# A change to a kernel

A Trainium2 kernel in raw Bass. Each change is traced through the code before it is run; then its result is given, and at the end why.

## The inputs

From the reference program:

~~~python
kernel_name = 'mk_perceiver_d1_seqx_r4_4cc269'
~~~

The reference program's inputs, by name, type and shape:

~~~text
x: float32 [8, 64, 512]
ctx_2048: float32 [8, 1601, 512]
L0_xattn_ln_w: float32 [512]
L0_xattn_ln_b: float32 [512]
L0_xattn_wq: float32 [2048, 512]
L0_xattn_wq_scale: float32 []
L0_xattn_q_in_scale: float32 [512]
L0_xattn_wqx: float32 [2048, 512]
L0_xattn_wqx_scale: float32 []
L0_xattn_qx_in_scale: float32 [512]
L0_xattn_wk: float32 [1024, 512]
L0_xattn_wk_scale: float32 []
L0_xattn_k_in_scale: float32 [512]
L0_xattn_wv: float32 [1024, 512]
L0_xattn_wv_scale: float32 []
L0_xattn_v_in_scale: float32 [512]
L0_xattn_w_kv_x: float32 [2048, 512]
L0_xattn_qln_w: float32 [128]
L0_xattn_qln_b: float32 [128]
L0_xattn_kln_w: float32 [128]
L0_xattn_kln_b: float32 [128]
L0_xattn_qxln_w: float32 [128]
L0_xattn_qxln_b: float32 [128]
L0_xattn_kxln_w: float32 [128]
L0_xattn_kxln_b: float32 [128]
L0_xattn_wproj: float32 [512, 4096]
L0_xattn_proj_w_scale: float32 []
L0_xattn_proj_in_scale: float32 []
L0_xattn_proj_smooth: float32 [4096]
L0_attn_w_qkv: float32 [512, 8192]
L0_attn_w_z: float32 [512, 4096]
L0_attn_w_b: float32 [512, 32]
L0_attn_w_a: float32 [512, 32]
L0_attn_conv_w: float32 [8192, 4]
L0_attn_dt_bias: float32 [32]
L0_attn_a_log: float32 [32]
L0_attn_norm_w: float32 [128]
L0_attn_w_out: float32 [4096, 512]
L0_ffn_gate_w: float32 [8, 512]
L0_ffn_w1: float32 [8, 1024, 512]
L0_ffn_w2: float32 [8, 512, 1024]
L0_ffn_w3: float32 [8, 1024, 512]
~~~

## The kernel

This version passes the check below. Parts that the changes do not touch are left out, as marked.

~~~python
import numpy as np
import concourse.bass as bass
from concourse import mybir
from contextlib import ExitStack
fp32 = mybir.dt.float32
f32r = mybir.dt.float32r
bf16 = mybir.dt.bfloat16
u16 = mybir.dt.uint16
ALU = mybir.AluOpType
ACT = mybir.ActivationFunctionType
AX = mybir.AxisListType
NB, SC, D = 8, 1601, 512
NEG = -1.0e30
VEC = {"ln_w": 0, "ln_b": 4, "s_q": 8, "s_qx": 12, "s_k": 16, "s_v": 20, "qln_w": 24, "qln_b": 25,
       "kln_w": 26, "kln_b": 27, "qxln_w": 28, "qxln_b": 29, "kxln_w": 30, "kxln_b": 31,
       "smooth": 32, "conv": 64, "norm_w": 320}
NVEC = 321
ROW = {"dt_bias": 0, "a_log": 32, "wq": 64, "wqx": 65, "wk": 66, "wv": 67, "pin": 68, "pw": 69}
NROW = 134
KIND = (0, 0, 0, 0, 1, 1, 1, 1, 2, 2, 3, 3)
NBLK = 15
ROWW = 528
TILES = [(128 * i, 128) for i in range(12)] + [(1536, 65)]
SCALE = 1.0 / float(np.sqrt(128.0))
class Steps:
    def __init__(self, sem):
        self.sem, self.n = sem, 0
# ... lines 28 to 33 left out
        self.sem, self.base = sem, base
    def at(self, n):
        return self.sem, self.base + n
def program(nc, x_in, vec_in, row_in, const_in, wattn_in, wk_in, wv_in, ctxt_in, ctxr_in, ctxn_in, wproj_in,
            wqkv_in, wz_in, wba_in, wout_in, gate_in, route_in, spare_in, moe_in, out):
    top = ExitStack()
    with top:
        def sem(name):
            return top.enter_context(nc.semaphore(name))
        def sems(name, n):
            return [sem(f"{name}{i}") for i in range(n)]
        def stack_sb(stack):
            return lambda name, shape, dt=fp32: stack.enter_context(nc.sbuf_tensor(name, shape, dt))
        def dram(name, shape):
            return nc.dram_tensor(name, shape, fp32, kind="Internal").ap()
# ... lines 49 to 60 left out
        ident, ubd = (cst[:, i, :] for i in range(2))
# ... lines 62 to 70 left out
        ps = top.enter_context(nc.psum_tensor("ps", [128, 4096], fp32))
        def bank(i, n=1):
            return ps[:, 512 * i:512 * (i + n)]
        def three(pe, dst, lh, ll, rh, rl, first, last):
            pe.matmul(dst, lh, rh, start=first, stop=False)
            pe.matmul(dst, lh, rl, start=False, stop=False)
            return pe.matmul(dst, ll, rh, start=False, stop=last)
        dv_step, ac_step, pe_step = sem("dv_step"), sem("ac_step"), sem("pe_step")
        vs, cs, ts = Steps(dv_step), Steps(ac_step), Steps(pe_step)
# ... lines 80 to 116 left out
        proj = sem("proj")
        hn_var, hn_rs, hn_nm = sem("hn_var"), sem("hn_rs"), sem("hn_nm")
        hn_ac, hn_dv = sem("hn_ac"), sem("hn_dv")
        turned, heads_out, vv_out = sem("turned"), sem("heads_out"), sem("vv_out")
# ... lines 121 to 356 left out
        sb2 = stack_sb(s2)
# ... lines 358 to 362 left out
        cnh = sb2("cnh", [128, 13, 512], f32r)
        cnl = sb2("cnl", [128, 13, 512], f32r)
        pth = sb2("pth", [128, 13, 128], f32r)
        ptl = sb2("ptl", [128, 13, 128], f32r)
        kf = sb2("kf", [128, 8, SC])
        qb = sb2("qb", [128, 8, 128])
        pr = sb2("pr", [128, 2, SC])
        cnr = pr[:, 1, 0:1024].rearrange("p (a n) -> p a n", a=2)
        pc = sb2("pc", [128, 512])
        xo = sb2("xo", [128, 2, 128])
        kn = pr[:, 0, 0:1024].rearrange("p (g d) -> p g d", g=8)
        kn0 = sb2("kn0", [128, 8, 128])
        sm = sb2("sm", [128, 8])
        mx, nb, rsum, rinv = (sm[:, 2 * k:2 * k + 2] for k in range(4))
        s2.close()
        s12.close()
        d_wv, d_qb = sem("d_wv"), sem("d_qb")
# ... lines 380 to 384 left out
        ct_high, ct_low, cn_high, cn_low = sem("ct_high"), sem("ct_low"), sem("cn_high"), sem("cn_low")
# ... lines 386 to 411 left out
        S = bank(0, 4).rearrange("p (g q t) -> p g q t", g=8, q=4)[:, :, 0:4:3, :]
# ... lines 413 to 468 left out
        def split_ctxt_dv(dv, n):
            w = TILES[n % 13][1]
            dv.wait_ge(ct_high, n + 1)
            dv.tensor_tensor(ctl[:, n % 2, :, 0:w], ctr[:, n % 3, :, 0:w], cth[:, n % 2, :, 0:w].bitcast(fp32),
                             ALU.subtract).then_inc(ct_low, 1)
        def split_ctxt_ac(ac, n):
            w = TILES[n % 13][1]
            ac.wait_ge(d_ct[n % 3], 16 * (n // 3 + 1))
            if n >= 2:
                ac.wait_ge(kx_done, n - 1)
            ac.activation(cth[:, n % 2, :, 0:w], ctr[:, n % 3, :, 0:w], ACT.Copy).then_inc(ct_high, 1)
# ... lines 480 to 517 left out
                    split_ctxt_ac(ac, 1)
        kx_done, kx_var, kx_rs, kx_nm = sem("kx_done"), sem("kx_var"), sem("kx_rs"), sem("kx_nm")
        kn_ac, kn_dv, k_turned, k_out = sem("kn_ac"), sem("kn_dv"), sem("k_turned"), sem("k_out")
        scored, neg_max, p_exp, p_turned = sem("scored"), sem("neg_max"), sem("p_exp"), sem("p_turned")
        p_high, p_low, pv_done, pc_out = sem("p_high"), sem("p_low"), sem("pv_done"), sem("pc_out")
        pc_turned, pcT_out, xo_done, xo_out = sem("pc_turned"), sem("pcT_out"), sem("xo_done"), sem("xo_out")
        KSET = [(0, 2, 6)[(i + 2) % 3] for i in range(13)]
        def ctxn_load(sp, n):
            b, i = divmod(n, 13)
            o, w = TILES[i]
            if n >= 2:
                sp.wait_ge(cn_low, n - 1)
            if b > 0 and i < 2:
                sp.wait_ge(p_turned, 32 * b)
            sp.dma_start(cnr[0:w, n % 2, :], ctxn_in[b, o:o + w, :]).then_inc(d_cn[n % 2], 16)
        def qb_load(sp, b):
            if b > 0:
                sp.wait_ge(scored, 16 * b)
            sp.dma_start(qb[:, :, :].rearrange("p g (h s) -> p g h s", h=2), qx_d[b]).then_inc(d_qb, 16)
        def xo_store(sp, b, g):
            sp.wait_ge(xo_out, 8 * b + g + 1)
            sp.dma_start(cat_d[16 + 2 * g:18 + 2 * g, :, 64 * b:64 * b + 64].rearrange("c p s -> p c s"),
                         xo[:, g % 2, :].rearrange("p (c s) -> p c s", c=2)).then_inc(d_xo[g % 2], 16)
        def s3_sp(sp):
# ... lines 542 to 555 left out
            for b in range(NB):
# ... lines 557 to 569 left out
                for g in range(8):
# ... lines 571 to 584 left out
                    if b == 7 and g == 7:
                        sp.wait_ge(pv_done, 64)
                        pw_load(sp, 2)
                        pw_load(sp, 3)
                    if g > 0:
                        xo_store(sp, b, g - 1)
        def kx_pe(pe, n, parts=(0, 1)):
            b, i = divmod(n, 13)
            w, s = TILES[i][1], n % 2
            if parts[0] == 0:
                pe.wait_ge(ct_low, n + 1)
                if n == 0:
                    pe.wait_ge(wk_low, 4)
                    pe.wait_ge(self_co[1], 4)
                elif i == 0:
                    pe.wait_ge(kn_ac, n)
                    pe.wait_ge(kn_dv, n)
                elif i in (1, 2):
                    if b == 0:
                        pe.wait_ge(self_sub, 4)
                    else:
                        pe.wait_ge(p_exp, 8 * b)
                elif i == 3 and b > 0:
                    pe.wait_ge(xo_out, 8 * b)
                else:
                    pe.wait_ge(kn_ac, n - 2)
                    pe.wait_ge(kn_dv, n - 2)
            for part in parts:
                for c in range(4):
                    f = three(pe, bank(KSET[i] + part)[0:w, :], cth[:, s, c, 0:w], ctl[:, s, c, 0:w],
                              wkh[:, c, 512 * part:512 * part + 512], wkl[:, c, 512 * part:512 * part + 512], c == 0, c == 3)
            if parts[-1] == 1:
                f.then_inc(kx_done, 1)
        def kx_turn_pe(pe, n):
            b, i = divmod(n, 13)
            w = TILES[i][1]
            src = kn if i else kn0
            pe.wait_ge(kn_ac, n + 1)
            pe.wait_ge(kn_dv, n + 1)
            for p in range(2):
                if n == 0:
                    pe.wait_ge(self_co[0], 4)
                elif i == 0:
                    pe.wait_ge(p_low, 32 * b - 1 + p)
                else:
                    pe.wait_ge(k_out, 2 * (n - 1) + p + 1)
                for g in range(4):
                    f = pe.transpose(bank(4 + p)[:, 128 * g:128 * g + w], src[0:w, 4 * p + g, :], ident[0:w, 0:w])
                f.then_inc(k_turned, 1)
        def score_pe(pe, b, g, w):
            m = 8 * b + g
            if w == 0:
                if g == 0:
                    pe.wait_ge(d_qb, 16 * (b + 1))
                    pe.wait_ge(kn_ac, 13 * b + 11)
                    pe.wait_ge(kn_dv, 13 * b + 11)
                else:
                    pe.wait_ge(p_exp, m)
            if w == 2 and g == 0:
                pe.wait_ge(kn_ac, 13 * b + 12)
                pe.wait_ge(kn_dv, 13 * b + 12)
            if g == 0:
                pe.wait_ge(k_out, 2 * (13 * b + min(4 * w + 3, 12)) + 2)
            o, width = 512 * w, min(512, SC - 512 * w)
            f = pe.matmul(ps[:, o:o + width], qb[:, g, :], kf[:, g, o:o + width], start=True, stop=True)
            if w >= 2:
                f.then_inc(scored, 1)
        def p_turn_pe(pe, b, g, parts):
            m, s = 8 * b + g, g % 2
            for w in parts:
                if w == 0:
                    pe.wait_ge(p_exp, m + 1)
                if w >= 2:
                    pe.wait_ge(p_low, 4 * m + w - 1)
                elif g > 0:
                    pe.wait_ge(p_low, 4 * (m - 1) + w + 3)
                else:
                    pe.wait_ge(k_out, 2 * (13 * b + 12) + w + 1)
                for i in range(4 * w, min(4 * w + 4, 13)):
                    o, n = TILES[i]
                    f = pe.transpose(bank(4 + w % 2)[0:n, 128 * (i % 4):128 * (i % 4) + 128], pr[:, s, o:o + n], ident)
                f.then_inc(p_turned, 1)
        def pv_pe(pe, b, g):
            m = 8 * b + g
            if m > 0:
                pe.wait_ge(pc_out, m)
            for i in range(13):
                w = TILES[i][1]
                if g == 0:
                    pe.wait_ge(cn_low, 13 * b + i + 1)
                if i % 4 == 0:
                    pe.wait_ge(p_low, 4 * m + i // 4 + 1)
                f = three(pe, bank(6), pth[0:w, i, :], ptl[0:w, i, :], cnh[0:w, i, :], cnl[0:w, i, :], i == 0, i == 12)
            f.then_inc(pv_done, 1)
        def pc_turn_pe(pe, m):
            pe.wait_ge(pc_out, m + 1)
            if m > 0:
                pe.wait_ge(xo_out, m)
            for c in range(4):
                f = pe.transpose(bank(7)[:, 128 * c:128 * c + 128], pc[:, 128 * c:128 * c + 128], ident)
            f.then_inc(pc_turned, 1)
        def xo_pe(pe, m):
            g = m % 8
            pe.wait_ge(pcT_out, m + 1)
            if m == 0:
                pe.wait_ge(d_wv, 32)
            for c in range(4):
                f = pe.matmul(bank(7)[:, 0:128], wv[:, c, 128 * g:128 * g + 128], pcT[:, c, :], start=c == 0, stop=c == 3)
            f.then_inc(xo_done, 1)
        def s3_pe(pe):
            kx_pe(pe, 0)
            for b in range(NB):
# ... lines 697 to 702 left out
                        xo_pe(pe, 8 * b - 1)
                    if i > 1:
                        kx_turn_pe(pe, n - 2)
                score_pe(pe, b, 0, 0)
                score_pe(pe, b, 0, 1)
                kx_turn_pe(pe, 13 * b + 11)
                score_pe(pe, b, 0, 2)
                kx_turn_pe(pe, 13 * b + 12)
                if b + 1 < NB:
                    kx_pe(pe, 13 * b + 13, (0,))
                score_pe(pe, b, 0, 3)
                if b + 1 < NB:
                    kx_pe(pe, 13 * b + 13, (1,))
                for g in range(8):
                    m = 8 * b + g
                    p_turn_pe(pe, b, g, (0, 1))
                    if g + 1 < 8:
                        for w in range(4):
                            score_pe(pe, b, g + 1, w)
                    p_turn_pe(pe, b, g, (2, 3))
                    if g == 0:
                        last = 13 * b + (14 if b + 1 < NB else 13)
                        pe.wait_ge(kn_ac, last)
                        pe.wait_ge(kn_dv, last)
                    else:
                        pc_turn_pe(pe, m - 1)
                    pv_pe(pe, b, g)
                    if g > 0:
                        xo_pe(pe, m - 1)
        def kx_stats_dv(dv, n):
            b, i = divmod(n, 13)
            w, s = TILES[i][1], i % 4
            src = bank(KSET[i], 2)[0:w, :]
            dv.wait_ge(kx_done, n + 1)
            for g in range(8):
                t = vs(dv.bn_stats(bns[0:w, s, g, :], src[:, 128 * g:128 * g + 128]))
            dv.wait_ge(dv_step, t)
            for g in range(8):
                t = vs(dv.bn_aggr(mv[0:w, s, g, :], bns[0:w, s, g, :]))
            dv.wait_ge(dv_step, t)
            dv.tensor_scalar(nv[0:w, s, :], mv[0:w, s, :, 1], 1e-5, None, ALU.add).then_inc(kx_var, 1)
        def kn_free(eng, n):
            b, i = divmod(n, 13)
            if i == 0 and b > 0:
                eng.wait_ge(k_turned, 2 * (n - 13) + 2)
            elif i == 1 and b > 0:
                eng.wait_ge(k_turned, 2 * (n - 2) + 2)
                eng.wait_ge(p_turned, 32 * b - 4)
            elif i > 1:
                eng.wait_ge(k_turned, 2 * (n - 1) + 2)
        def kx_norm_dv(dv, n):
            b, i = divmod(n, 13)
            w, s = TILES[i][1], i % 4
            src = bank(KSET[i], 2)[0:w, :]
            dst = kn if i else kn0
            dv.wait_ge(kx_rs, n + 1)
            dv.scalar_tensor_tensor(nmr[0:w, s, :], mv[0:w, s, :, 0], -1.0, rs[0:w, s, :],
                                    ALU.mult, ALU.mult).then_inc(kx_nm, 1)
            kn_free(dv, n)
            for g in range(4, 8):
                f = dv.tensor_scalar(dst[0:w, g, :], src[:, 128 * g:128 * g + 128], mv[0:w, s, g, 0:1],
                                     rs[0:w, s, g:g + 1], ALU.subtract, ALU.mult)
            f.then_inc(kn_dv, 1)
        def split_ctxn_dv(dv, n):
            i = n % 13
            w = TILES[i][1]
            dv.wait_ge(cn_high, n + 1)
            dv.tensor_tensor(cnl[0:w, i, :], cnr[0:w, n % 2, :], cnh[0:w, i, :].bitcast(fp32),
                             ALU.subtract).then_inc(cn_low, 1)
        def softmax_dv(dv, b, g):
            m, s = 8 * b + g, g % 2
            dv.wait_ge(scored, 2 * m + 2)
            t = vs(dv.tensor_reduce(mx[:, s:s + 1], ps[:, 0:SC], AX.X, ALU.max))
            dv.wait_ge(dv_step, t)
            dv.tensor_scalar(nb[:, s:s + 1], mx[:, s:s + 1], -SCALE, None, ALU.mult).then_inc(neg_max, 1)
        def rinv_dv(dv, b, g):
            s = g % 2
            dv.wait_ge(p_exp, 8 * b + g + 1)
            return vs(dv.reciprocal(rinv[:, s:s + 1], rsum[:, s:s + 1]))
        def p_low_dv(dv, b, g, parts):
            m = 8 * b + g
            for w in parts:
                n = 65 if w == 3 else 128
                q = min(4, 13 - 4 * w)
                src = bank(4 + w % 2)[0:n, 0:128 * q].rearrange("p (i q) -> p i q", i=q)
                dv.wait_ge(p_high, 4 * m + w + 1)
                dv.tensor_tensor(ptl[0:n, 4 * w:4 * w + q, :], src, pth[0:n, 4 * w:4 * w + q, :].bitcast(fp32),
                                 ALU.subtract).then_inc(p_low, 1)
        def s3_dv(dv):
            kx_stats_dv(dv, 0)
            for c in range(2):
                dv.wait_ge(d_co[c], 64)
            for c in range(4):
                dv.wait_ge(d_qx[c], 64)
            dv.wait_ge(self_o, 8)
            split_ctxt_dv(dv, 2)
            kx_norm_dv(dv, 0)
            for b in range(NB):
                for i in range(1, 13):
                    n = 13 * b + i
                    if i > 1:
                        kx_stats_dv(dv, n - 1)
                    if i > 2:
                        kx_norm_dv(dv, n - 2)
                    split_ctxn_dv(dv, n - 1)
                    if i + 2 < 13 or (i == 11 and b + 1 < NB):
                        split_ctxt_dv(dv, n + 2)
                kx_stats_dv(dv, 13 * b + 12)
                kx_norm_dv(dv, 13 * b + 11)
                kx_norm_dv(dv, 13 * b + 12)
                dv.wait_ge(scored, 16 * b + 1)
                dv.tensor_reduce(mx[:, 0:1], ps[:, 0:1536], AX.X, ALU.max)
                dv.wait_ge(scored, 16 * b + 2)
                t = vs(dv.tensor_reduce(nb[:, 0:1], ps[:, 1536:SC], AX.X, ALU.max))
                dv.wait_ge(dv_step, t)
                t = vs(dv.tensor_tensor(mx[:, 0:1], mx[:, 0:1], nb[:, 0:1], ALU.max))
                dv.wait_ge(dv_step, t)
                dv.tensor_scalar(nb[:, 0:1], mx[:, 0:1], -SCALE, None, ALU.mult).then_inc(neg_max, 1)
                t_rinv = {0: rinv_dv(dv, b, 0)}
                split_ctxn_dv(dv, 13 * b + 12)
                for g in range(8):
                    m = 8 * b + g
                    if g == 0 and b + 1 < NB:
                        kx_stats_dv(dv, 13 * b + 13)
                    p_low_dv(dv, b, g, (0, 1))
                    if g == 0 and b + 1 < NB:
                        kx_norm_dv(dv, 13 * b + 13)
                    if g + 1 < 8:
                        softmax_dv(dv, b, g + 1)
                        t_rinv[g + 1] = rinv_dv(dv, b, g + 1)
                    p_low_dv(dv, b, g, (2, 3))
                    if b == 7:
                        quantize_cat_dv(dv, g)
                    if b == 7 and g == 7:
                        split_proj_dv(dv, 0)
                        split_proj_dv(dv, 1)
                    if g == 7 and b + 1 < NB:
                        split_ctxt_dv(dv, 13 * b + 14)
                        split_ctxt_dv(dv, 13 * b + 15)
                    dv.wait_ge(pv_done, m + 1)
                    dv.wait_ge(dv_step, t_rinv[g])
                    if m > 0:
                        dv.wait_ge(pc_turned, m)
                    dv.tensor_scalar(pc[:, :], bank(6), rinv[:, g % 2:g % 2 + 1], None, ALU.mult).then_inc(pc_out, 1)
        def kx_norm_ac(ac, n):
            b, i = divmod(n, 13)
            w, s = TILES[i][1], i % 4
            src = bank(KSET[i], 2)[0:w, :]
            dst = kn if i else kn0
            ac.wait_ge(kx_nm, n + 1)
            kn_free(ac, n)
            for g in range(4):
                f = ac.activation(dst[0:w, g, :], src[:, 128 * g:128 * g + 128], ACT.Identity,
                                  scale=rs[0:w, s, g:g + 1], bias=nmr[0:w, s, g:g + 1])
            f.then_inc(kn_ac, 1)
        def k_out_ac(ac, n):
            b, i = divmod(n, 13)
            o, w = TILES[i]
            if i == 0 and b > 0:
                ac.wait_ge(scored, 16 * b)
            for p in range(2):
                ac.wait_ge(k_turned, 2 * n + p + 1)
                ac.activation(kf[:, 4 * p:4 * p + 4, o:o + w], bank(4 + p).rearrange("p (g t) -> p g t", g=4)[:, :, 0:w],
                              ACT.Identity, scale=vec[:, 30:31], bias=vec[:, 31:32]).then_inc(k_out, 1)
        def split_ctxn_ac(ac, n):
            b, i = divmod(n, 13)
            w = TILES[i][1]
            ac.wait_ge(d_cn[n % 2], 16 * (n // 2 + 1))
            if i == 0 and b > 0:
                ac.wait_ge(pv_done, 8 * b)
            ac.activation(cnh[0:w, i, :], cnr[0:w, n % 2, :], ACT.Copy).then_inc(cn_high, 1)
        def p_exp_ac(ac, b, g):
            m, s = 8 * b + g, g % 2
            ac.wait_ge(neg_max, m + 1)
            if g == 0:
                ac.wait_ge(k_turned, 2 * (13 * b + 12) + 2)
            elif g == 1:
                ac.wait_ge(cn_low, 13 * b + 13)
            else:
                ac.wait_ge(p_turned, 4 * (m - 2) + 4)
            ac.activation(pr[:, s, :], ps[:, 0:SC], ACT.Exp, scale=SCALE, bias=nb[:, s:s + 1],
                          accum_out=rsum[:, s:s + 1]).then_inc(p_exp, 1)
        def p_high_ac(ac, b, g, parts):
            m = 8 * b + g
            for w in parts:
                n = 65 if w == 3 else 128
                q = min(4, 13 - 4 * w)
                src = bank(4 + w % 2)[0:n, 0:128 * q].rearrange("p (i q) -> p i q", i=q)
                ac.wait_ge(p_turned, 4 * m + w + 1)
                if w == 0 and m > 0:
                    ac.wait_ge(pv_done, m)
                ac.activation(pth[0:n, 4 * w:4 * w + q, :], src, ACT.Copy).then_inc(p_high, 1)
        def pcT_ac(ac, m):
            ac.wait_ge(pc_turned, m + 1)
            if m > 0:
                ac.wait_ge(xo_done, m)
            ac.activation(pcT[:, :, :].rearrange("p c i -> p (c i)"), bank(7), ACT.Copy).then_inc(pcT_out, 1)
        def xo_ac(ac, m):
            s = m % 2
            ac.wait_ge(xo_done, m + 1)
            if m >= 2:
                ac.wait_ge(d_xo[s], 16 * (m // 2))
            ac.activation(xo[:, s, :], bank(7)[:, 0:128], ACT.Copy).then_inc(xo_out, 1)
        def s3_ac(ac):
# ... lines 907 to 913 left out
            for b in range(NB):
# ... lines 915 to 928 left out
                k_out_ac(ac, 13 * b + 11)
                kx_norm_ac(ac, 13 * b + 12)
                k_out_ac(ac, 13 * b + 12)
                p_exp_ac(ac, b, 0)
                split_ctxn_ac(ac, 13 * b + 12)
                for g in range(8):
                    m = 8 * b + g
                    p_high_ac(ac, b, g, (0, 1))
                    if g == 0 and b + 1 < NB:
                        kx_norm_ac(ac, 13 * b + 13)
                    if g + 1 < 8:
                        p_exp_ac(ac, b, g + 1)
                    p_high_ac(ac, b, g, (2, 3))
                    if g > 0:
                        pcT_ac(ac, m - 1)
                    if b == 7:
                        scale_cat_ac(ac, g)
                    if b == 7 and g == 7:
                        split_proj_ac(ac, 0)
                        split_proj_ac(ac, 1)
                    if g == 7 and b + 1 < NB:
                        split_ctxt_ac(ac, 13 * b + 14)
                        split_ctxt_ac(ac, 13 * b + 15)
                    if g > 0:
                        xo_ac(ac, m - 1)
        def s3_po(po):
            po.wait_ge(ln_done, 4)
            for n in range(13 * NB):
                w, s = TILES[n % 13][1], n % 13 % 4
                po.wait_ge(kx_var, n + 1)
                po.tensor_tensor(rs[0:w, s, :], nv[0:w, s, :], half[0:w, 0:8], ALU.pow).then_inc(kx_rs, 1)
# ... lines 960 to 988 left out
        def pw_load(sp, j):
            if j >= 4:
                sp.wait_ge(pw_split, j - 3)
            sp.dma_start(proj_raw(j), wproj_in[4 * j:4 * j + 4].rearrange("c p t -> p c t")).then_inc(d_pw[j % 4].sem, 16)
# ... lines 993 to 1006 left out
        def scale_cat_ac(ac, u):
            ac.wait_ge(d_ca[u % 2], 16 * (u // 2 + 1))
            if u >= 2:
                ac.wait_ge(cat_q, u - 1)
            for c in range(2):
                f = ac.activation(yb3[:, u % 2, c, :], ca[:, u % 2, c, :], ACT.Copy, scale=rsc[:, 16 + 2 * u + c:17 + 2 * u + c])
            f.then_inc(cat_y, 1)
# ... lines 1014 to 1033 left out
        def s4_pe(pe):
            for j in range(8):
                pe.wait_ge(pw_split, j + 1)
                pe.wait_ge(cat_q, 2 * j + 2)
                if j == 0:
                    pe.wait_ge(p_exp, 64)
                for i in range(4):
                    for c in range(4):
                        lhs = cq[:, j % 4, c, 128 * i:128 * i + 128]
# ... lines 1043 to 1087 left out
        def quantize_cat_dv(dv, u):
            yb, j = yb3[:, u % 2, :, :], u // 2
            dv.wait_ge(cat_y, u + 1)
            t = quantize_first(dv, yb, mb3, mb3)
            dv.wait_ge(dv_step, t)
            t = vs(dv.tensor_tensor(yb, yb, mb3[:, :, :], ALU.add))
            dv.wait_ge(dv_step, t)
            if j >= 4:
                dv.wait_ge(pw_used, j - 3)
            dv.tensor_tensor(cq[:, j % 4, 2 * (u % 2):2 * (u % 2) + 2, :], yb, mb3[:, :, :],
                             ALU.subtract).then_inc(cat_q, 1)
# ... lines 1099 to 1185 left out
        qkv_high, qkv_split, qkv_done = sem("qkv_high"), sem("qkv_split"), sem("qkv_done")
# ... lines 1187 to 1195 left out
        kq_done, kqs_out, zeroed = Again(ln_var, 1), Again(ln_rs, 1), Again(ln_done, 4)
        g_masked, b_scaled, decay = Again(x_turned, 4), Again(lnT_done, 4), Again(quant_y, 5)
        aq_out, at_out, sso_out = Again(quant_x, 4), Again(w_high, 12), Again(w_split, 12)
        solved, apA, apB = Again(proj, 48), Again(hn_var, 10), Again(hn_rs, 10)
        apC, apD, apA_out = Again(hn_nm, 10), Again(hn_ac, 10), Again(hn_dv, 10)
        apB_out, apC_out, apD_out = Again(turned, 40), Again(heads_out, 40), Again(vv_out, 8)
        rms_in, rms_out = Again(self_s, 4), Again(self_sub, 4)
        NPOS = 96
        def conv_of(s):
            return s if s < 32 else None if s % 2 == 0 else 32 + (s - 32) // 2
# ... lines 1206 to 1912 left out
        RAW = 6
# ... lines 1914 to 1949 left out
        before = sb8("before", [128, 4, 8])
# ... lines 1951 to 1963 left out
        lgT_out, lg_turned, lg_sub, lg_exp = Again(xo_out, 64), Again(cat_y, 16), Again(cat_q, 16), Again(pw_high, 8)
        sel_out, ranked, pos_out, eb_out = Again(pw_split, 8), Again(attn_out, 4), Again(pw_used, 7), Again(wba_high, 1)
        mo_high, mo_low, mine_out = Again(k_turned, 208), Again(k_out, 208), Again(scored, 128)
        up1_done, up3_done, down_done = Again(neg_max, 64), Again(p_exp, 64), Again(qkv_done, 96)
        h_silu, h_mul, h_turned = Again(p_turned, 256), Again(p_high, 256), Again(p_low, 256)
        h_high, h_low, y_out = Again(pv_done, 64), Again(pc_out, 64), Again(qkv_split, 64)
        xs_turned, xT_high, xT_low, row_kept = Again(tap0, 64), Again(conv_out, 64), Again(silu_out, 64), Again(cv_turned, 64)
        tagged, token_kept, wrow_out = Again(sq_out, 32), Again(sq_sum, 32), Again(vb_out, 32)
        NU = 2 * NBLK
        CHUNKS = [c for u in range(NU + 2) for c in ((u, 0), (u, 1), (u - 2, 2)) if 0 <= c[0] < NU]
        SLOT = {c: q for q, c in enumerate(CHUNKS)}
        def chunk_consumed(eng, q):
            u, k = CHUNKS[q]
            eng.wait_ge(*(up1_done, up3_done, down_done)[k].at(u + 1))
# ... lines 1978 to 2322 left out
_ORDER = ["x", "vec", "row", "const", "wattn", "wk", "wv", "ctxt", "ctxr", "ctxn", "wproj",
          "wqkv", "wz", "wba", "wout", "gate", "route", "spare", "moe"]
def layout(inputs):
    a = {k: np.asarray(v) for k, v in inputs.items()}
    X = {k[9:]: v for k, v in a.items() if k.startswith("L0_xattn_")}
    A = {k[8:]: v for k, v in a.items() if k.startswith("L0_attn_")}
    M = {k[7:]: v for k, v in a.items() if k.startswith("L0_ffn_")}
# ... lines 2330 to 2351 left out
    route = np.concatenate([(k < i), np.ones((128, 128)), np.tile(128.0 * np.arange(4), (128, 1)),
                            np.arange(512).reshape(4, 128).T, np.tile(np.arange(8), (128, 1)),
                            np.tile(np.arange(NBLK), (128, 1))], axis=1).astype(np.float32)
# ... lines 2355 to 2368 left out
def kernel(**inputs):
# ... lines 2370 to 2374 left out
    for name in _ORDER:
        v = np.ascontiguousarray(laid[name])
        arrays["in_" + name] = v
        args.append(nc.dram_tensor("in_" + name, v.shape, mybir.dt.from_np(v.dtype), kind="ExternalInput").ap())
    args.append(nc.dram_tensor("out_0", (512, 512), fp32, kind="ExternalOutput").ap())
# ... lines 2380 to 2383 left out
~~~

## The check

Each version is built for the chip and then run in the instruction-level simulator with its race detector on. The run must end, and the outputs must be finite and agree with the reference within bounds. A version can fail by a data race, a semaphore race, a deadlock, NaN or inf, wrong values, a read of memory that it has not written, or a refusal by the build. The simulator fills memory that was never written with NaN and refuses most reads of bytes that still belong to an earlier tile. The race detector takes semaphore waits and drains, with what follows from them, as order. Queue order serves between TensorE's matmuls and transposes, except in the row-tile case below; on another engine it does not order a compute instruction's write after an earlier compute instruction's read, whatever the distance. It also counts as data races, when nothing orders them, two engines on one PSUM bank and 32-partition quadrant, reads included; two matmuls from different row tiles of one tiling mode into one bank and quadrant; and two Pool instructions in which different Q7 cores both read or both write the same 16 partitions, the cores being counted from each operand's start partition. A wait on an engine's compute instruction covers its earlier compute instructions. Most reads of SBUF or PSUM bytes last written under another tensor's name are refused, padding included.

## Change 1, to the kernel above

~~~diff
--- before.py
+++ after.py
@@ -366,14 +366,15 @@
         ptl = sb2("ptl", [128, 13, 128], f32r)
         kf = sb2("kf", [128, 8, SC])
         qb = sb2("qb", [128, 8, 128])
-        pr = sb2("pr", [128, 2, SC])
-        cnr = pr[:, 1, 0:1024].rearrange("p (a n) -> p a n", a=2)
+        es = sb2("es", [128, 1664])
+        cnr = sb2("cnr", [128, 2, 512])
         pc = sb2("pc", [128, 512])
         xo = sb2("xo", [128, 2, 128])
-        kn = pr[:, 0, 0:1024].rearrange("p (g d) -> p g d", g=8)
+        kn = es[:, 0:1024].rearrange("p (g d) -> p g d", g=8)
         kn0 = sb2("kn0", [128, 8, 128])
-        sm = sb2("sm", [128, 8])
-        mx, nb, rsum, rinv = (sm[:, 2 * k:2 * k + 2] for k in range(4))
+        cm, dg, cs_, one = (sb2(n, [128, 128]) for n in ("cm", "dg", "cs_", "one"))
+        sm = sb2("sm", [128, 4])
+        mx, rinv = (sm[:, 2 * k:2 * k + 2] for k in range(2))
         s2.close()
         s12.close()
         d_wv, d_qb = sem("d_wv"), sem("d_qb")
@@ -518,17 +519,18 @@
                     split_ctxt_ac(ac, 1)
         kx_done, kx_var, kx_rs, kx_nm = sem("kx_done"), sem("kx_var"), sem("kx_rs"), sem("kx_nm")
         kn_ac, kn_dv, k_turned, k_out = sem("kn_ac"), sem("kn_dv"), sem("k_turned"), sem("k_out")
-        scored, neg_max, p_exp, p_turned = sem("scored"), sem("neg_max"), sem("p_exp"), sem("p_turned")
+        scored, col_max, p_exp, max_turned = sem("scored"), sem("col_max"), sem("p_exp"), sem("max_turned")
+        row_max, max_spread, p_sub = Again(hn_var, 10), Again(hn_rs, 10), Again(hn_nm, 10)
+        p_used, p_summed, row_summed = Again(hn_ac, 10), Again(hn_dv, 10), Again(turned, 40)
         p_high, p_low, pv_done, pc_out = sem("p_high"), sem("p_low"), sem("pv_done"), sem("pc_out")
         pc_turned, pcT_out, xo_done, xo_out = sem("pc_turned"), sem("pcT_out"), sem("xo_done"), sem("xo_out")
+        turn_ps, spread_ps, sum_ps = ps[:, 1664:1792], ps[:, 1792:1920], ps[:, 1920:1921]
         KSET = [(0, 2, 6)[(i + 2) % 3] for i in range(13)]
         def ctxn_load(sp, n):
             b, i = divmod(n, 13)
             o, w = TILES[i]
             if n >= 2:
                 sp.wait_ge(cn_low, n - 1)
-            if b > 0 and i < 2:
-                sp.wait_ge(p_turned, 32 * b)
             sp.dma_start(cnr[0:w, n % 2, :], ctxn_in[b, o:o + w, :]).then_inc(d_cn[n % 2], 16)
         def qb_load(sp, b):
             if b > 0:
@@ -588,10 +590,10 @@
                         pw_load(sp, 3)
                     if g > 0:
                         xo_store(sp, b, g - 1)
-        def kx_pe(pe, n, parts=(0, 1)):
+        def kx_pe(pe, n, parts=(0, 1), chunks=(0, 1, 2, 3)):
             b, i = divmod(n, 13)
             w, s = TILES[i][1], n % 2
-            if parts[0] == 0:
+            if parts[0] == 0 and chunks[0] == 0:
                 pe.wait_ge(ct_low, n + 1)
                 if n == 0:
                     pe.wait_ge(wk_low, 4)
@@ -602,18 +604,20 @@
                 elif i in (1, 2):
                     if b == 0:
                         pe.wait_ge(self_sub, 4)
+                    elif i == 1:
+                        pe.wait_ge(*p_sub.at(32 * b))
                     else:
-                        pe.wait_ge(p_exp, 8 * b)
+                        pe.wait_ge(pc_out, 8 * b)
                 elif i == 3 and b > 0:
                     pe.wait_ge(xo_out, 8 * b)
                 else:
                     pe.wait_ge(kn_ac, n - 2)
                     pe.wait_ge(kn_dv, n - 2)
             for part in parts:
-                for c in range(4):
+                for c in chunks:
                     f = three(pe, bank(KSET[i] + part)[0:w, :], cth[:, s, c, 0:w], ctl[:, s, c, 0:w],
                               wkh[:, c, 512 * part:512 * part + 512], wkl[:, c, 512 * part:512 * part + 512], c == 0, c == 3)
-            if parts[-1] == 1:
+            if parts[-1] == 1 and chunks[-1] == 3:
                 f.then_inc(kx_done, 1)
         def kx_turn_pe(pe, n):
             b, i = divmod(n, 13)
@@ -625,57 +629,76 @@
                 if n == 0:
                     pe.wait_ge(self_co[0], 4)
                 elif i == 0:
-                    pe.wait_ge(p_low, 32 * b - 1 + p)
+                    pe.wait_ge(pc_out, 8 * b)
                 else:
                     pe.wait_ge(k_out, 2 * (n - 1) + p + 1)
                 for g in range(4):
                     f = pe.transpose(bank(4 + p)[:, 128 * g:128 * g + w], src[0:w, 4 * p + g, :], ident[0:w, 0:w])
                 f.then_inc(k_turned, 1)
-        def score_pe(pe, b, g, w):
+        def score_pe(pe, b, g, tiles):
             m = 8 * b + g
-            if w == 0:
+            for i in tiles:
+                o, w = TILES[i]
                 if g == 0:
-                    pe.wait_ge(d_qb, 16 * (b + 1))
-                    pe.wait_ge(kn_ac, 13 * b + 11)
-                    pe.wait_ge(kn_dv, 13 * b + 11)
-                else:
-                    pe.wait_ge(p_exp, m)
-            if w == 2 and g == 0:
-                pe.wait_ge(kn_ac, 13 * b + 12)
-                pe.wait_ge(kn_dv, 13 * b + 12)
-            if g == 0:
-                pe.wait_ge(k_out, 2 * (13 * b + min(4 * w + 3, 12)) + 2)
-            o, width = 512 * w, min(512, SC - 512 * w)
-            f = pe.matmul(ps[:, o:o + width], qb[:, g, :], kf[:, g, o:o + width], start=True, stop=True)
-            if w >= 2:
-                f.then_inc(scored, 1)
-        def p_turn_pe(pe, b, g, parts):
-            m, s = 8 * b + g, g % 2
-            for w in parts:
-                if w == 0:
-                    pe.wait_ge(p_exp, m + 1)
-                if w >= 2:
-                    pe.wait_ge(p_low, 4 * m + w - 1)
-                elif g > 0:
-                    pe.wait_ge(p_low, 4 * (m - 1) + w + 3)
-                else:
-                    pe.wait_ge(k_out, 2 * (13 * b + 12) + w + 1)
-                for i in range(4 * w, min(4 * w + 4, 13)):
-                    o, n = TILES[i]
-                    f = pe.transpose(bank(4 + w % 2)[0:n, 128 * (i % 4):128 * (i % 4) + 128], pr[:, s, o:o + n], ident)
-                f.then_inc(p_turned, 1)
+                    if i == 0:
+                        pe.wait_ge(d_qb, 16 * (b + 1))
+                        pe.wait_ge(kn_ac, 13 * b + 11)
+                        pe.wait_ge(kn_dv, 13 * b + 11)
+                    elif i == 8:
+                        pe.wait_ge(kn_ac, 13 * b + 12)
+                        pe.wait_ge(kn_dv, 13 * b + 12)
+                    pe.wait_ge(k_out, 2 * (13 * b + i) + 2)
+                elif i % 4 == 0:
+                    pe.wait_ge(*p_sub.at(4 * (m - 1) + i // 4 + 1))
+                f = pe.matmul(ps[0:w, o:o + 128], kf[:, g, o:o + w], qb[:, g, :], start=True, stop=True)
+                if i >= 11:
+                    f.then_inc(scored, 1)
+        def max_turn_pe(pe, m):
+            pe.wait_ge(col_max, m + 1)
+            pe.transpose(turn_ps, cm[:, :], ident).then_inc(max_turned, 1)
+        def max_spread_pe(pe, m):
+            pe.wait_ge(*row_max.at(m + 1))
+            if m > 0:
+                pe.wait_ge(*p_sub.at(4 * m))
+            pe.matmul(spread_ps, one[:, :], dg[:, :], start=True, stop=True).then_inc(max_spread.sem, 1)
+        def row_sum_pe(pe, m):
+            pe.wait_ge(*p_summed.at(m + 1))
+            if m > 0:
+                pe.wait_ge(pc_out, m)
+            pe.matmul(sum_ps, cs_[:, :], one[:, 0:1], start=True, stop=True).then_inc(row_summed.sem, 1)
         def pv_pe(pe, b, g):
             m = 8 * b + g
-            if m > 0:
-                pe.wait_ge(pc_out, m)
+            if m > 1:
+                pe.wait_ge(pc_out, m - 1)
+            if g == 0:
+                pe.wait_ge(k_out, 2 * (13 * b + 12) + 2)
+            early, late = (3, 5) if g > 0 else (8, 10)
             for i in range(13):
                 w = TILES[i][1]
                 if g == 0:
                     pe.wait_ge(cn_low, 13 * b + i + 1)
                 if i % 4 == 0:
                     pe.wait_ge(p_low, 4 * m + i // 4 + 1)
-                f = three(pe, bank(6), pth[0:w, i, :], ptl[0:w, i, :], cnh[0:w, i, :], cnl[0:w, i, :], i == 0, i == 12)
-            f.then_inc(pv_done, 1)
+                f = three(pe, bank(4 + m % 2), pth[0:w, i, :], ptl[0:w, i, :], cnh[0:w, i, :], cnl[0:w, i, :], i == 0, i == 12)
+                if i == 12:
+                    f.then_inc(pv_done, 1)
+                elif i % 4 == 3:
+                    f.then_inc(p_used.sem, 1)
+                if i == early:
+                    if g + 1 < 8:
+                        max_turn_pe(pe, m + 1)
+                    if g == 1:
+                        last = 13 * b + (14 if b + 1 < NB else 13)
+                        pe.wait_ge(kn_ac, last)
+                        pe.wait_ge(kn_dv, last)
+                    if g > 0:
+                        pc_turn_pe(pe, m - 1)
+                    row_sum_pe(pe, m)
+                if i == late:
+                    if g + 1 < 8:
+                        max_spread_pe(pe, m + 1)
+                    if g > 0:
+                        xo_pe(pe, m - 1)
         def pc_turn_pe(pe, m):
             pe.wait_ge(pc_out, m + 1)
             if m > 0:
@@ -703,32 +726,25 @@
                         xo_pe(pe, 8 * b - 1)
                     if i > 1:
                         kx_turn_pe(pe, n - 2)
-                score_pe(pe, b, 0, 0)
-                score_pe(pe, b, 0, 1)
+                score_pe(pe, b, 0, range(0, 8))
                 kx_turn_pe(pe, 13 * b + 11)
-                score_pe(pe, b, 0, 2)
+                score_pe(pe, b, 0, range(8, 12))
                 kx_turn_pe(pe, 13 * b + 12)
                 if b + 1 < NB:
-                    kx_pe(pe, 13 * b + 13, (0,))
-                score_pe(pe, b, 0, 3)
+                    kx_pe(pe, 13 * b + 13, (0,), (0, 1))
+                score_pe(pe, b, 0, (12,))
                 if b + 1 < NB:
-                    kx_pe(pe, 13 * b + 13, (1,))
+                    kx_pe(pe, 13 * b + 13, (0,), (2, 3))
+                max_turn_pe(pe, 8 * b)
+                if b + 1 < NB:
+                    kx_pe(pe, 13 * b + 13, (1,), (0, 1))
+                max_spread_pe(pe, 8 * b)
+                if b + 1 < NB:
+                    kx_pe(pe, 13 * b + 13, (1,), (2, 3))
                 for g in range(8):
-                    m = 8 * b + g
-                    p_turn_pe(pe, b, g, (0, 1))
                     if g + 1 < 8:
-                        for w in range(4):
-                            score_pe(pe, b, g + 1, w)
-                    p_turn_pe(pe, b, g, (2, 3))
-                    if g == 0:
-                        last = 13 * b + (14 if b + 1 < NB else 13)
-                        pe.wait_ge(kn_ac, last)
-                        pe.wait_ge(kn_dv, last)
-                    else:
-                        pc_turn_pe(pe, m - 1)
+                        score_pe(pe, b, g + 1, range(13))
                     pv_pe(pe, b, g)
-                    if g > 0:
-                        xo_pe(pe, m - 1)
         def kx_stats_dv(dv, n):
             b, i = divmod(n, 13)
             w, s = TILES[i][1], i % 4
@@ -747,7 +763,8 @@
                 eng.wait_ge(k_turned, 2 * (n - 13) + 2)
             elif i == 1 and b > 0:
                 eng.wait_ge(k_turned, 2 * (n - 2) + 2)
-                eng.wait_ge(p_turned, 32 * b - 4)
+                eng.wait_ge(p_low, 32 * b)
+                eng.wait_ge(*p_summed.at(8 * b))
             elif i > 1:
                 eng.wait_ge(k_turned, 2 * (n - 1) + 2)
         def kx_norm_dv(dv, n):
@@ -769,25 +786,54 @@
             dv.wait_ge(cn_high, n + 1)
             dv.tensor_tensor(cnl[0:w, i, :], cnr[0:w, n % 2, :], cnh[0:w, i, :].bitcast(fp32),
                              ALU.subtract).then_inc(cn_low, 1)
-        def softmax_dv(dv, b, g):
-            m, s = 8 * b + g, g % 2
+        def piece(a, p, n=128):
+            q = min(4, 13 - 4 * p)
+            return a[0:n, 512 * p:512 * p + 128 * q].rearrange("p (i q) -> p i q", i=q)
+        def col_max_dv(dv, m):
+            dv.wait_ge(scored, 2 * m + 1)
+            t = vs(dv.tensor_reduce(cm[:, :], ps[:, 0:1536].rearrange("p (i q) -> p q i", i=12), AX.X, ALU.max))
             dv.wait_ge(scored, 2 * m + 2)
-            t = vs(dv.tensor_reduce(mx[:, s:s + 1], ps[:, 0:SC], AX.X, ALU.max))
-            dv.wait_ge(dv_step, t)
-            dv.tensor_scalar(nb[:, s:s + 1], mx[:, s:s + 1], -SCALE, None, ALU.mult).then_inc(neg_max, 1)
-        def rinv_dv(dv, b, g):
-            s = g % 2
-            dv.wait_ge(p_exp, 8 * b + g + 1)
-            return vs(dv.reciprocal(rinv[:, s:s + 1], rsum[:, s:s + 1]))
-        def p_low_dv(dv, b, g, parts):
-            m = 8 * b + g
-            for w in parts:
-                n = 65 if w == 3 else 128
-                q = min(4, 13 - 4 * w)
-                src = bank(4 + w % 2)[0:n, 0:128 * q].rearrange("p (i q) -> p i q", i=q)
-                dv.wait_ge(p_high, 4 * m + w + 1)
-                dv.tensor_tensor(ptl[0:n, 4 * w:4 * w + q, :], src, pth[0:n, 4 * w:4 * w + q, :].bitcast(fp32),
+            dv.wait_ge(dv_step, t)
+            dv.tensor_tensor(cm[0:65, :], cm[0:65, :], ps[0:65, 1536:1664], ALU.max).then_inc(col_max, 1)
+        def row_max_dv(dv, m):
+            s = m % 2
+            dv.wait_ge(max_turned, m + 1)
+            t = vs(dv.tensor_reduce(mx[:, s:s + 1], turn_ps, AX.X, ALU.max))
+            dv.wait_ge(dv_step, t)
+            dv.tensor_scalar(dg[:, :], ident, mx[:, s:s + 1], None, ALU.mult).then_inc(row_max.sem, 1)
+        def p_sub_dv(dv, m):
+            dv.wait_ge(*max_spread.at(m + 1))
+            t = vs(dv.tensor_copy(cm[:, :], spread_ps))
+            if m % 8 == 0:
+                dv.wait_ge(k_turned, 2 * (13 * (m // 8) + 12) + 2)
+            else:
+                dv.wait_ge(p_low, 4 * m)
+                dv.wait_ge(*p_summed.at(m))
+            dv.wait_ge(dv_step, t)
+            for p in range(4):
+                n = 65 if p == 3 else 128
+                q = 1 if p == 3 else 4
+                dv.tensor_tensor(piece(es, p, n), piece(ps, p, n), cm[0:n, :].unsqueeze(1).to_broadcast([n, q, 128]),
+                                 ALU.subtract).then_inc(p_sub.sem, 1)
+        def p_sum_dv(dv, m):
+            dv.wait_ge(p_exp, 4 * m + 4)
+            dv.tensor_reduce(cs_[:, :], es[:, :].rearrange("p (i q) -> p q i", i=13), AX.X, ALU.add).then_inc(p_summed.sem, 1)
+        def rinv_dv(dv, m):
+            dv.wait_ge(*row_summed.at(m + 1))
+            return vs(dv.reciprocal(rinv[:, m % 2:m % 2 + 1], sum_ps))
+        def p_low_dv(dv, m, parts):
+            for p in parts:
+                n = 65 if p == 3 else 128
+                q = min(4, 13 - 4 * p)
+                dv.wait_ge(p_high, 4 * m + p + 1)
+                dv.tensor_tensor(ptl[0:n, 4 * p:4 * p + q, :], piece(es, p, n), pth[0:n, 4 * p:4 * p + q, :].bitcast(fp32),
                                  ALU.subtract).then_inc(p_low, 1)
+        def pc_dv(dv, m, t_rinv):
+            dv.wait_ge(pv_done, m + 1)
+            dv.wait_ge(dv_step, t_rinv)
+            if m > 0:
+                dv.wait_ge(pc_turned, m)
+            dv.tensor_scalar(pc[:, :], bank(4 + m % 2), rinv[:, m % 2:m % 2 + 1], None, ALU.mult).then_inc(pc_out, 1)
         def s3_dv(dv):
             kx_stats_dv(dv, 0)
             for c in range(2):
@@ -795,6 +841,8 @@
             for c in range(4):
                 dv.wait_ge(d_qx[c], 64)
             dv.wait_ge(self_o, 8)
+            vs(dv.memset(one[:, :], 1.0))
+            vs(dv.memset(es[64:128, 1536:1664], 0.0))
             split_ctxt_dv(dv, 2)
             kx_norm_dv(dv, 0)
             for b in range(NB):
@@ -810,27 +858,23 @@
                 kx_stats_dv(dv, 13 * b + 12)
                 kx_norm_dv(dv, 13 * b + 11)
                 kx_norm_dv(dv, 13 * b + 12)
-                dv.wait_ge(scored, 16 * b + 1)
-                dv.tensor_reduce(mx[:, 0:1], ps[:, 0:1536], AX.X, ALU.max)
-                dv.wait_ge(scored, 16 * b + 2)
-                t = vs(dv.tensor_reduce(nb[:, 0:1], ps[:, 1536:SC], AX.X, ALU.max))
-                dv.wait_ge(dv_step, t)
-                t = vs(dv.tensor_tensor(mx[:, 0:1], mx[:, 0:1], nb[:, 0:1], ALU.max))
-                dv.wait_ge(dv_step, t)
-                dv.tensor_scalar(nb[:, 0:1], mx[:, 0:1], -SCALE, None, ALU.mult).then_inc(neg_max, 1)
-                t_rinv = {0: rinv_dv(dv, b, 0)}
+                col_max_dv(dv, 8 * b)
                 split_ctxn_dv(dv, 13 * b + 12)
+                row_max_dv(dv, 8 * b)
+                p_sub_dv(dv, 8 * b)
+                p_low_dv(dv, 8 * b, range(4))
+                p_sum_dv(dv, 8 * b)
                 for g in range(8):
                     m = 8 * b + g
-                    if g == 0 and b + 1 < NB:
-                        kx_stats_dv(dv, 13 * b + 13)
-                    p_low_dv(dv, b, g, (0, 1))
+                    if g + 1 < 8:
+                        col_max_dv(dv, m + 1)
+                        row_max_dv(dv, m + 1)
+                        if g == 0 and b + 1 < NB:
+                            kx_stats_dv(dv, 13 * b + 13)
+                        p_sub_dv(dv, m + 1)
                     if g == 0 and b + 1 < NB:
                         kx_norm_dv(dv, 13 * b + 13)
-                    if g + 1 < 8:
-                        softmax_dv(dv, b, g + 1)
-                        t_rinv[g + 1] = rinv_dv(dv, b, g + 1)
-                    p_low_dv(dv, b, g, (2, 3))
+                    t_rinv = rinv_dv(dv, m)
                     if b == 7:
                         quantize_cat_dv(dv, g)
                     if b == 7 and g == 7:
@@ -839,11 +883,13 @@
                     if g == 7 and b + 1 < NB:
                         split_ctxt_dv(dv, 13 * b + 14)
                         split_ctxt_dv(dv, 13 * b + 15)
-                    dv.wait_ge(pv_done, m + 1)
-                    dv.wait_ge(dv_step, t_rinv[g])
-                    if m > 0:
-                        dv.wait_ge(pc_turned, m)
-                    dv.tensor_scalar(pc[:, :], bank(6), rinv[:, g % 2:g % 2 + 1], None, ALU.mult).then_inc(pc_out, 1)
+                    if g + 1 < 8:
+                        p_low_dv(dv, m + 1, range(2))
+                        p_sum_dv(dv, m + 1)
+                        p_low_dv(dv, m + 1, (2,))
+                    pc_dv(dv, m, t_rinv)
+                    if g + 1 < 8:
+                        p_low_dv(dv, m + 1, (3,))
         def kx_norm_ac(ac, n):
             b, i = divmod(n, 13)
             w, s = TILES[i][1], i % 4
@@ -871,27 +917,20 @@
             if i == 0 and b > 0:
                 ac.wait_ge(pv_done, 8 * b)
             ac.activation(cnh[0:w, i, :], cnr[0:w, n % 2, :], ACT.Copy).then_inc(cn_high, 1)
-        def p_exp_ac(ac, b, g):
-            m, s = 8 * b + g, g % 2
-            ac.wait_ge(neg_max, m + 1)
-            if g == 0:
-                ac.wait_ge(k_turned, 2 * (13 * b + 12) + 2)
-            elif g == 1:
-                ac.wait_ge(cn_low, 13 * b + 13)
-            else:
-                ac.wait_ge(p_turned, 4 * (m - 2) + 4)
-            ac.activation(pr[:, s, :], ps[:, 0:SC], ACT.Exp, scale=SCALE, bias=nb[:, s:s + 1],
-                          accum_out=rsum[:, s:s + 1]).then_inc(p_exp, 1)
-        def p_high_ac(ac, b, g, parts):
-            m = 8 * b + g
-            for w in parts:
-                n = 65 if w == 3 else 128
-                q = min(4, 13 - 4 * w)
-                src = bank(4 + w % 2)[0:n, 0:128 * q].rearrange("p (i q) -> p i q", i=q)
-                ac.wait_ge(p_turned, 4 * m + w + 1)
-                if w == 0 and m > 0:
+        def p_exp_ac(ac, m, p):
+            n = 65 if p == 3 else 128
+            ac.wait_ge(*p_sub.at(4 * m + p + 1))
+            ac.activation(piece(es, p, n), piece(es, p, n), ACT.Exp, scale=SCALE).then_inc(p_exp, 1)
+        def p_high_ac(ac, m, p):
+            n = 65 if p == 3 else 128
+            q = min(4, 13 - 4 * p)
+            ac.wait_ge(p_exp, 4 * m + p + 1)
+            if m > 0:
+                if p < 3:
+                    ac.wait_ge(*p_used.at(3 * (m - 1) + p + 1))
+                else:
                     ac.wait_ge(pv_done, m)
-                ac.activation(pth[0:n, 4 * w:4 * w + q, :], src, ACT.Copy).then_inc(p_high, 1)
+            ac.activation(pth[0:n, 4 * p:4 * p + q, :], piece(es, p, n), ACT.Copy).then_inc(p_high, 1)
         def pcT_ac(ac, m):
             ac.wait_ge(pc_turned, m + 1)
             if m > 0:
@@ -929,18 +968,29 @@
                 k_out_ac(ac, 13 * b + 11)
                 kx_norm_ac(ac, 13 * b + 12)
                 k_out_ac(ac, 13 * b + 12)
-                p_exp_ac(ac, b, 0)
                 split_ctxn_ac(ac, 13 * b + 12)
+                m = 8 * b
+                p_exp_ac(ac, m, 0)
+                for p in range(3):
+                    p_exp_ac(ac, m, p + 1)
+                    p_high_ac(ac, m, p)
+                p_high_ac(ac, m, 3)
+                if b + 1 < NB:
+                    kx_norm_ac(ac, 13 * b + 13)
                 for g in range(8):
                     m = 8 * b + g
-                    p_high_ac(ac, b, g, (0, 1))
-                    if g == 0 and b + 1 < NB:
-                        kx_norm_ac(ac, 13 * b + 13)
-                    if g + 1 < 8:
-                        p_exp_ac(ac, b, g + 1)
-                    p_high_ac(ac, b, g, (2, 3))
                     if g > 0:
                         pcT_ac(ac, m - 1)
+                    if g + 1 < 8:
+                        p_exp_ac(ac, m + 1, 0)
+                    if g > 0:
+                        xo_ac(ac, m - 1)
+                    if g + 1 < 8:
+                        p_exp_ac(ac, m + 1, 1)
+                        p_high_ac(ac, m + 1, 0)
+                        p_exp_ac(ac, m + 1, 2)
+                        p_exp_ac(ac, m + 1, 3)
+                        p_high_ac(ac, m + 1, 1)
                     if b == 7:
                         scale_cat_ac(ac, g)
                     if b == 7 and g == 7:
@@ -949,8 +999,9 @@
                     if g == 7 and b + 1 < NB:
                         split_ctxt_ac(ac, 13 * b + 14)
                         split_ctxt_ac(ac, 13 * b + 15)
-                    if g > 0:
-                        xo_ac(ac, m - 1)
+                    if g + 1 < 8:
+                        p_high_ac(ac, m + 1, 2)
+                        p_high_ac(ac, m + 1, 3)
         def s3_po(po):
             po.wait_ge(ln_done, 4)
             for n in range(13 * NB):
@@ -1036,7 +1087,7 @@
                 pe.wait_ge(pw_split, j + 1)
                 pe.wait_ge(cat_q, 2 * j + 2)
                 if j == 0:
-                    pe.wait_ge(p_exp, 64)
+                    pe.wait_ge(*p_sub.at(256))
                 for i in range(4):
                     for c in range(4):
                         lhs = cq[:, j % 4, c, 128 * i:128 * i + 128]
@@ -1196,9 +1247,9 @@
         kq_done, kqs_out, zeroed = Again(ln_var, 1), Again(ln_rs, 1), Again(ln_done, 4)
         g_masked, b_scaled, decay = Again(x_turned, 4), Again(lnT_done, 4), Again(quant_y, 5)
         aq_out, at_out, sso_out = Again(quant_x, 4), Again(w_high, 12), Again(w_split, 12)
-        solved, apA, apB = Again(proj, 48), Again(hn_var, 10), Again(hn_rs, 10)
-        apC, apD, apA_out = Again(hn_nm, 10), Again(hn_ac, 10), Again(hn_dv, 10)
-        apB_out, apC_out, apD_out = Again(turned, 40), Again(heads_out, 40), Again(vv_out, 8)
+        solved, apA, apB = Again(proj, 48), Again(hn_var, 74), Again(hn_rs, 74)
+        apC, apD, apA_out = Again(hn_nm, 266), Again(hn_ac, 202), Again(hn_dv, 74)
+        apB_out, apC_out, apD_out = Again(turned, 104), Again(heads_out, 40), Again(vv_out, 8)
         rms_in, rms_out = Again(self_s, 4), Again(self_sub, 4)
         NPOS = 96
         def conv_of(s):
@@ -1964,8 +2015,8 @@
         lgT_out, lg_turned, lg_sub, lg_exp = Again(xo_out, 64), Again(cat_y, 16), Again(cat_q, 16), Again(pw_high, 8)
         sel_out, ranked, pos_out, eb_out = Again(pw_split, 8), Again(attn_out, 4), Again(pw_used, 7), Again(wba_high, 1)
         mo_high, mo_low, mine_out = Again(k_turned, 208), Again(k_out, 208), Again(scored, 128)
-        up1_done, up3_done, down_done = Again(neg_max, 64), Again(p_exp, 64), Again(qkv_done, 96)
-        h_silu, h_mul, h_turned = Again(p_turned, 256), Again(p_high, 256), Again(p_low, 256)
+        up1_done, up3_done, down_done = Again(col_max, 64), Again(p_exp, 256), Again(qkv_done, 96)
+        h_silu, h_mul, h_turned = Again(max_turned, 64), Again(p_high, 256), Again(p_low, 256)
         h_high, h_low, y_out = Again(pv_done, 64), Again(pc_out, 64), Again(qkv_split, 64)
         xs_turned, xT_high, xT_low, row_kept = Again(tap0, 64), Again(conv_out, 64), Again(silu_out, 64), Again(cv_turned, 64)
         tagged, token_kept, wrow_out = Again(sq_out, 32), Again(sq_sum, 32), Again(vb_out, 32)
~~~

### Trace

1. The hunks in order.
   - Buffers: `pr` becomes `es` [128,1664] and a separate `cnr`. `cm`, `dg`, `cs_`, `one` are new, and `sm` shrinks.
   - Semaphores: `col_max` and `max_turned` are new. `row_max`, `max_spread`, `p_sub`, `p_used`, `p_summed`, `row_summed` sit on the hn_* family and `turned`. `turn_ps`, `spread_ps`, `sum_ps` are ps columns 1664 to 1920.
   - Loads: `ctxn_load` loses its `p_turned` wait.
   - `kx_pe`: gains `chunks` and new waits.
   - `kx_turn_pe`: waits on `pc_out` for i = 0.
   - `score_pe`: writes scores transposed, 13 tiles.
   - `pv_pe`: alternates banks 4 and 5, with turn, spread, row sum and xo inside it.
   - DVE: column max, row max, subtract, sum and reciprocal, with `one` and the tail of `es` set by memset.
   - ACT: Exp in place by pieces, then high parts.
   - Constants: `Again` bases change, and `s4_pe` waits on `p_sub`.

2. Space. Old `pr` is 2*1601*4 = 12808 bytes and `sm` 32, so 12840. New: `es` 6656, `cnr` 4096, four at 512 = 2048, `sm` 16, so 12816. It does not grow, so no space fault arises here.

3. Bases. Over 64 heads, `row_max` adds 64 to hn_var: 74. `max_spread` takes hn_rs to 74. `p_sub` adds 4*64 to hn_nm: 266. `p_used` adds 3*64 to hn_ac: 202. `p_summed` gives hn_dv 74, and `row_summed` takes `turned` from 40 to 104. `p_exp` now counts 256 and `max_turned` 64. All agree with the diff.

4. Is any byte read before it is written? `p_sum_dv` reads all 128 partitions of `es`, tile 12 included. The subtract for p = 3 writes partitions 0:65, and `dv.memset(es[64:128, 1536:1664], 0.0)` covers the rest. `kn` touches only columns 0:1024. The max takes tile 12 only for 0:65, and `cm` was filled by the first reduce. `turn_ps` and `spread_ps` are written whole by one PE instruction each. Nothing unwritten is read.

5. Is `cm` overwritten while the previous subtract still reads it? `col_max_dv(m+1)` waits scored 2m+3, from tile 11, which within a block covers only three of the `p_sub` pieces of m. The fourth reads `cm[0:65]`. `p_sum_dv(m)` comes between on DVE and waits `p_exp` 4m+4, whose Exp waited `p_sub` 4m+4. That closes it. The copy of `spread_ps` into `cm` follows `max_spread`, whose PE wait on `row_max` follows `max_turned`, so the transpose's read is finished too.

6. Deadlock, first trips. Before the g loop, DVE and ACT finish head 0's subtract, Exp, high, low and sum. In pv(0), i = 8 needs `col_max` 2, which DVE gives after score(1). i = 10 needs `row_max` 2, which follows `max_turned` 2. `p_high_ac(1, 0)` needs `p_used` 1, given at i = 3 of pv(0). `p_high_ac(1, 3)` needs `pv_done` 1. `pc_dv(0)` precedes `p_low_dv(1, (3,))` and needs only pv(0) and rinv(0). In pv(1), i = 3 needs `col_max` 3: DVE reaches it after `p_low_dv(1, (3,))`, which needs nothing beyond pv(0). For block end, `kx_norm_ac(13)` needs `kx_nm`, given after `p_sub_dv(1)`, whose inputs are ready by i = 10 of pv(0). No cycle appears.

7. Accumulation. kx(13) uses KSET[0] = 6, so banks 6 and 7. The score tile 12, turn and spread between its chunks use bank 3. The `start` of those clears only bank 3's bits. pv is in banks 4 and 5, while xo and pc_turn are in bank 7, held back by `kn_ac`/`kn_dv` at g = 1. Sums stay intact.

8. Bank arithmetic for the new PSUM pieces: a bank is 512 columns, so bank 3 is 1536 to 2047. It holds score tile 12 (1536:1664), `turn_ps` (1664:1792), `spread_ps` (1792:1920) and `sum_ps` (1920). All share one bank, and the Trainium skill's page on PSUM asks for ordering by bank and quadrant, not by address. Each PE write to bank 3 therefore has to be ordered against each DVE read of it.

9. b = 0, g = 0, pv(0), i = 8 (early). PE issues `max_turn_pe(pe, 1)`: the transpose into `turn_ps` increments `max_turned` to 2. g = 0 skips pc_turn, then `row_sum_pe(pe, 0)` follows: `pe.wait_ge(*p_summed.at(1))`, no `pc_out` wait for m = 0, and a matmul writes `sum_ps` in bank 3 on all partitions. DVE meanwhile is in `row_max_dv(1)`: `dv.wait_ge(max_turned, 2)`, then `tensor_reduce(mx, turn_ps)` reads bank 3 on all quadrants. Does anything order this read and the matmul? `p_summed` 1 comes from `p_sum_dv(0)`, before the g loop and so before `col_max_dv(1)`. It says nothing of row_max(1). In the other direction, the reduce waits only for the transpose, issued before the row sum. Nothing orders the pair, and the matmul can start as soon as the transpose leaves.

10. Middle trip, m = 9, g = 1: PE does max_turn(10), the waits for kn, `pc_turn_pe(8)` with `pc_out` 9, then row_sum(9) with `p_summed` 10 and `pc_out` 9. On DVE `pc_dv(8)` and `p_sum_dv(9)` both belong to the g = 0 pass, before `row_max_dv(10)`. The same pair is open again, and it recurs for every g up to 6. At g = 7 no max_turn is issued.

11. A second pair. DVE runs p_sub(m), then rinv(m-1), which reads `sum_ps`. Score tile 12 of m+1 writes bank 3 after waiting only `p_sub` 4m+4, which precedes that reciprocal. A wait that would cover it, `pc_out` m, comes later, inside pv(m). Also open, with m = 1 the first case.

12. Remaining places. Score tiles 0 to 11 wait for the `p_sub` piece of their own bank, which closes them. `cnr` has its own bytes now, and `cn_low` n-1 guards the slot. The `es` overwrite by p_sub(m) waits `p_low` 4m and `p_summed` m. `dg` is rewritten after `max_turned` m+1, later on the PE queue than the spread matmul of m that read it. pc in bank 4 + m%2 is guarded by `pc_out` m-1. cat_load and others are not shown and do not bear on this.

13. Weighing. The bank 3 pair of step 9 is open on every schedule and is met first, at the row sum of head 0. Step 11's comes one head later. No build refusal, deadlock or wrong count was found ahead of them. The forecast is a data race: TensorE's row-sum matmul against VectorE's read of `turn_ps` in bank 3.

Verdict before the run: it fails with a data race (chance of passing: 4 in 100).

### Result

The version failed with a data race.

~~~text
PsumBankConflict: PSUM bank conflict (core 0): DVE READ(ps) and the earlier PE WRITE(ps) both use PSUM bank 3, partitions 0-31, and nothing orders them: the earlier instruction is PE instruction #1217 and engine DVE is only synchronized with PE instructions through #1216.
Prior Instruction I-19364 :  PE Matmult wait:S[hn_dv]>=11 out=[dt.float32@ps_set+1920:[[4096, 128], [1, 1]]] in=[dt.float32@one_set:[[128, 128], [1, 1]], dt.float32@cs__set:[[128, 128], [1, 128]]] start_tensor_calc=True stop_tensor_calc=True tile_size=(128, 128) tile_position=(0, 0)  update:S[turned]++1
Current Instruction I-3536 : DVE TensorReduce wait:S[max_turned]>=2 out=[dt.float32@sm_set+1:[[4, 128], [1, 1]]] in=[dt.float32@ps_set+1664:[[4096, 128], [1, 128]]] op=AluOpType.max axis=AxisListType.X  update:S[dv_step]++1
~~~

## Trying a fix

Step 9: the write at `ps_set+1920` under `hn_dv`>=11 is `row_sum_pe(0)`; the read at +1664 is `row_max_dv(1)`. The row sum needs `row_max` before it and `max_spread` behind it. Step 11's `rinv_dv` read needs cover before tile 12; `s4_pe`, likely in bank 3, gets a changed wait too.

~~~diff
--- before.py
+++ after.py
@@ -651,4 +651,6 @@
                 elif i % 4 == 0:
                     pe.wait_ge(*p_sub.at(4 * (m - 1) + i // 4 + 1))
+                    if i == 12:
+                        pe.wait_ge(p_low, 4 * (m - 1) + 1)
                 f = pe.matmul(ps[0:w, o:o + 128], kf[:, g, o:o + w], qb[:, g, :], start=True, stop=True)
                 if i >= 11:
@@ -694,6 +696,8 @@
                     if g > 0:
                         pc_turn_pe(pe, m - 1)
+                if i == late:
+                    if g + 1 < 8:
+                        pe.wait_ge(*row_max.at(m + 2))
                     row_sum_pe(pe, m)
-                if i == late:
                     if g + 1 < 8:
                         max_spread_pe(pe, m + 1)
@@ -1088,5 +1092,5 @@
                 pe.wait_ge(cat_q, 2 * j + 2)
                 if j == 0:
-                    pe.wait_ge(*p_sub.at(256))
+                    pe.wait_ge(pc_out, 64)
                 for i in range(4):
                     for c in range(4):
~~~

The row sum now follows `row_max_dv(m+1)`, and VectorE's next bank 3 read waits for the spread matmul behind it. The `p_low` wait covers `rinv_dv(m-2)` before tile 12, and `pc_out` 64 covers `rinv_dv(63)`. None of the three waits needs later TensorE work in the printed code, and no count or space total changes. The remaining risk is a hidden fault in left-out lines or in the reused hn semaphores; a pass is likelier than not. Chance of passing: 77 in 100.

The patched version passed the check.

The passing run confirms the row sum's new place and the deadlock-free order of the patched version, which was not run on a chip. It cures the fault and keeps the packed bank 3. The tile 12 and `s4_pe` hunks were not tested alone, and the latter rests on left-out lines. `pc_out` 64 also waits for `pc_dv(63)`, more than the reciprocal needs. Given up are the earlier place of the row sum and tile 12's freedom from `p_low`. The text before the run holds for g < 7 only: at g = 7 the row sum has no `row_max` wait, and VectorE's next read of bank 3 is `rinv_dv(m)`, which waits for the row sum itself.

## Why change 1 failed

The deciding rule is in the check's text and on the Trainium skill's page on PSUM: two engines on one bank and 32-partition quadrant must be ordered, whatever the columns. Before the change TensorE wrote only scores there in the head loop. `score_pe` for a later head waited for `p_exp`, whose Exp waited for `neg_max`, behind VectorE's reads.

A chip is exposed too: the PSUM page reports an error and mostly wrong data for colliding reads when the accesses coincide. That timing was not run.

The trace in hindsight. Step 9 decided it, and its counts recount correctly.

Step 12 has three false statements. "later on the PE queue than the spread matmul of m": `max_turned` m+1 comes from the transpose of head m, which precedes that head's spread; the previous reader of `dg` is the spread of m-1. "Score tiles 0 to 11 wait for the `p_sub` piece": only for g > 0; at g = 0 they wait on `k_out`, with `kn_ac` and `kn_dv` waits before tiles 0 and 8. "The `es` overwrite by p_sub(m) waits `p_low` 4m and `p_summed` m": only where m % 8 is not 0; for the first head of a block `p_sub_dv` waits on `k_turned` instead.

Step 11 is too general. `rinv_dv(m-1)` comes after `p_sub_dv(m)` only where m % 8 is not 0, and score tile 12 of a block's first head waits on `k_out`, not on `p_sub`. The pair is open for tile 12 of heads g = 2 to 7 of a block.

Of the two pairs in steps 9 and 11, the failing run confirms step 9's only. Step 11's pair was never reported. It stands open in the failing code, and the patched version closes it with the `p_low` wait before tile 12. Step 6's finding of no cycle could not be tested by the failing run; the patched version, with its added waits, ran to the end.

To carry over. When TensorE results are packed into one PSUM bank, check each access to it by another engine against every TensorE write to the same bank and 32-partition quadrant, not only the write being read. Either the access must be ordered after the write or the write after the access, since distinct columns do not separate them.
